# A change to a kernel

A Trainium2 kernel in raw Bass. Each change is traced through the code before it is run; then its result is given, and at the end why.

## The inputs

The reference program's inputs, by name, type and shape:

~~~text
x: float32 [2, 1024, 256]
ctx_1024: float32 [2, 77, 256]
fside_1x16xSxS2_0: float32 [1, 16, 1024, 77]
mask_Bx1x1xS2_ff0: float32 [2, 1, 1, 77]
L0_attn_Wq: float32 [256, 256]
L0_attn_Wk: float32 [256, 256]
L0_attn_Wv: float32 [256, 256]
L0_attn_Wff: float32 [256, 256]
L0_attn_bff: float32 [256]
L0_xattn_Wq: float32 [256, 1024]
L0_xattn_Wk: float32 [256, 1024]
L0_xattn_Wv: float32 [256, 1024]
L0_xattn_Wo: float32 [1024, 256]
L0_xattn_bo: float32 [256]
L0_ffn_ln_g: float32 [256]
L0_ffn_ln_b: float32 [256]
L0_ffn_attn_w: float32 [256, 256]
L0_ffn_attn_b: float32 [256]
L0_ffn_gate_w: float32 [256, 8]
L0_ffn_w1: float32 [8, 256, 1024]
L0_ffn_b1: float32 [8, 1024]
L0_ffn_w2: float32 [8, 1024, 256]
L0_ffn_b2: float32 [8, 256]
L0_ffn_next_w: float32 [256, 256]
L0_ffn_next_b: float32 [256]
L1_attn_adj_rows: int32 [32768]
L1_attn_adj_cols: int32 [32768]
L1_attn_adj_vals: float32 [32768]
L1_attn_wq: float32 [256, 64]
L1_attn_wk: float32 [256, 64]
L1_attn_wv_w: float32 [256, 256]
L1_attn_wv_b: float32 [256]
L1_attn_qkv_w: float32 [256, 1536]
L1_attn_out_w: float32 [512, 256]
L1_attn_out_b: float32 [256]
L1_attn_conv_w: float32 [8, 1, 33, 1]
L1_xattn_Wq: float32 [256, 1024]
L1_xattn_Wk: float32 [256, 1024]
L1_xattn_Wv: float32 [256, 1024]
L1_xattn_Wo: float32 [1024, 256]
L1_ffn_Wg: float32 [8, 256, 256]
L1_ffn_Wu: float32 [8, 256, 256]
L1_ffn_Wd: float32 [8, 256, 256]
L1_ffn_Wr: float32 [256, 8]
L1_ffn_temperature: float32 [1]
~~~

## The kernel

This version passes the check below. Parts that the changes do not touch are left out, as marked.

~~~python
from contextlib import ExitStack
import numpy as np
import concourse.bass as bass
from concourse import mybir
F32 = mybir.dt.float32
F32R = mybir.dt.float32r
BF16 = mybir.dt.bfloat16
I32 = mybir.dt.int32
ALU = mybir.AluOpType
ACT = mybir.ActivationFunctionType
AX = mybir.AxisListType.X
class Signal:
    def __init__(self, sem, raised=0):
        self.sem, self.raised, self.base, self.step = sem, raised, raised, 1
    def up(self):
        self.raised += self.step
        return self.sem, self.step
    def take(self, step):
        self.base, self.step = self.raised, step
# ... lines 20 to 24 left out
    def __init__(self, e, order):
        self.e, self.order, self.passed = e, order, {}
    def wait_ge(self, signal, n):
        self.wait_value(signal, signal.base + n * signal.step)
# ... lines 29 to 32 left out
    def step(self, ins, signal=None):
        signal = signal or self.order
        ins.then_inc(*signal.up())
        self.wait_ge(signal, signal.count)
# ... lines 37 to 40 left out
    def __init__(self, nc, ctx, A):
        self.nc, self.ctx, self.A = nc, ctx, A
        self.idle = [Signal(ctx.enter_context(nc.semaphore(f"s{i}"))) for i in range(150)]
        self.taken = []
        orders = [self.lasting() for _ in range(5)]
        self.pe, self.dve, self.act, self.pool, self.sp = [
            Engine(e, o) for e, o in zip((nc.tensor, nc.vector, nc.scalar, nc.gpsimd, nc.sync), orders)]
        self.orders = orders
        self.ends = []
    def lasting(self, step=1):
        return self.idle.pop(0).take(step)
    def semaphore_for(self, step=1):
# ... lines 53 to 55 left out
    def signals(self, n, step=1):
        return [self.semaphore_for(step) for _ in range(n)]
    def landing(self):
        return self.semaphore_for(16)
# ... lines 60 to 63 left out
    def behind(self, engine):
        for s, value in self.ends:
            engine.wait_value(s, value)
# ... lines 67 to 73 left out
    def sb(self, c, name, shape, dt=F32):
        return c.enter_context(self.nc.sbuf_tensor(name, shape, dt))
def mm(pe, o, l, r, first=True, last=True):
    return pe.e.matmul(o, l, r, start=first, stop=last, skip_group_check=True)
def tt(v, o, a, b, op):
    return v.e.tensor_tensor(o, a, b, op)
def ts(v, o, a, s1, s2, op0, op1):
    if op1 is None:
        return v.e.tensor_scalar(o, a, s1, None, op0)
    return v.e.tensor_scalar(o, a, s1, s2, op0, op1)
def sst(v, o, a, s, b, op0, op1):
    return v.e.scalar_tensor_tensor(out=o, in0=a, scalar=s, in1=b, op0=op0, op1=op1)
def red(v, o, i, op):
    return v.e.tensor_reduce(o, i, AX, op)
def raw(ap):
    return ap.bitcast(F32) if ap.dtype == F32R else ap
def dma(q, o, i):
    return q.e.dma_start(raw(o), raw(i))
def numbered(jobs):
    n, out = {}, {}
    for job in jobs:
        n[job[0]] = out[job] = n.get(job[0], 0) + 1
    return out
class Edges:
# ... lines 98 to 100 left out
    def __init__(self, K, c):
        self.K = K
        nc, sb = K.nc, K.sb
        self.adj = nc.dram_tensor("adj", [1024 * 1024 + 128, 1], F32, kind="Internal").ap()
        self.kdram = nc.dram_tensor("adj_key", [256, 128], F32, kind="Internal").ap()
        self.EE, self.IXE = K.EE, K.IXE
        self.KC = sb(c, "e_KC", [128, 256])
        self.VP = sb(c, "e_VP", [128, 256, 5], BF16)
        self.KR = sb(c, "e_KR", [128, 2, self.NB, 128])
        self.GP = sb(c, "e_GP", [128, 2])
        self.TH = sb(c, "e_TH", [128, 2])
        self.PL = sb(c, "e_PL", [128, 4])
        self.EQ = sb(c, "e_EQ", [128, self.RING, self.NB, 128], BF16)
        self.EP = sb(c, "e_EP", [128, 256, 5])
        self.EF = sb(c, "e_EF", [128, 64])
        self.EA = sb(c, "e_EA", [128, 64])
        self.own = sb(c, "e_own", [128, 1])
        self.zt = sb(c, "e_zt", [128, 256])
        with ExitStack() as early:
            self.ER = sb(early, "e_ER", [128, 2, 128], I32)
            self.EC = sb(early, "e_EC", [128, 2, 128], I32)
            self.EV = sb(early, "e_EV", [128, 2, 128])
            self.EH = sb(early, "e_EH", [128, 2, 128])
            self.EL = sb(early, "e_EL", [128, 2, 128])
            self.EG = sb(early, "e_EG", [128, 2, 128])
        self.edges_in = K.lasting(16)
        self.key_dve, self.key_out, self.turn_pe = K.lasting(), K.lasting(16), K.lasting()
        self.kc_dve, self.vp_dve, self.consts = K.lasting(), K.lasting(), K.lasting()
        self.place_dve, self.power_act = K.lasting(), K.lasting()
        self.keys_in = [K.lasting(16) for _ in range(2)]
        self.equal_pool, self.sum_pe, self.part_act = [K.lasting() for _ in range(3)]
        self.ready_dve, self.zero_pool, self.zero_out = K.lasting(), K.lasting(), K.lasting(16)
        self.added = [K.lasting(16) for _ in range(2)]
        self.sent = 0
# ... lines 135 to 158 left out
        ins = ts(v, self.PL[:, 2:3], self.PL[:, 0:1], 64.0, None, ALU.is_lt, None)
# ... lines 160 to 164 left out
        ins = ts(v, self.PL[:, 2:3], self.PL[:, 2:3], 2.0 ** 100, None, ALU.mult, None)
# ... lines 166 to 183 left out
        ins = ts(v, self.GP[:, 1:2], self.PL[:, 0:1], -log4, 95 * log4, ALU.mult, ALU.add)
# ... lines 185 to 189 left out
    def edges_sp(self, sp):
        A = self.K.A
# ... lines 192 to 248 left out
        for _ in range(n):
# ... lines 250 to 264 left out
def norm_dve(K, v, k, src, dst, var_dve, sd_act, done):
    st = K.stt[:, k % 4, :]
# ... lines 267 to 271 left out
def norm_act(K, s, k, n, var_dve, sd_act):
    st = K.stt[:, k % 4, :]
    s.wait_ge(var_dve, n)
    s.e.activation(st[:, 9:10], st[:, 7:8], ACT.Sqrt, bias=K.epsc[:, 0:1]).then_inc(*sd_act.up())
def stats_dve(K, v, var_dve, sd_act, before):
    SA = K.SA
    for i in range(16):
        before(i)
        ins = v.e.bn_stats(SA[:, i, 0:6], K.X[:, i, :])
    v.step(ins)
    for i in range(16):
        ins = v.e.bn_aggr(SA[:, i, 6:8], SA[:, i, 0:6])
    ins.then_inc(*var_dve.up())
    v.wait_ge(sd_act, var_dve.count)
    v.step(v.e.reciprocal(SA[:, :, 8], SA[:, :, 9]))
def stats_act(K, s, n, var_dve, sd_act):
    s.wait_ge(var_dve, n)
    s.e.activation(K.SA[:, :, 9], K.SA[:, :, 7], ACT.Sqrt, bias=K.epsc[:, 0:1]).then_inc(*sd_act.up())
def standard(K, v, i, dst):
    return v.e.tensor_scalar(dst, K.X[:, i, :], K.SA[:, i, 6:7], K.SA[:, i, 8:9], ALU.subtract, ALU.mult)
def stage_a(K, block):
    A, X, XT, ident, bank = K.A, K.X, K.XT, K.ident, K.bank
    pe, v, s, g, sp = K.pe, K.dve, K.act, K.pool, K.sp
    c = ExitStack()
    sb = K.sb
    NP = 7
    PB = [sb(c, f"a_P{i}", [128, 2, 512]) for i in range(NP)]
# ... lines 299 to 302 left out
    QS = [sb(c, f"a_QS{i}", [128, 2, 1024], F32R) for i in range(3)]
    KS = [sb(c, f"a_KS{i}", [128, 2, 1024], F32R) for i in range(3)]
    HL = K.HL
# ... lines 306 to 308 left out
    WL = [PB[NP - 2 + i][:, 0, :].rearrange("p (k n) -> p k n", k=2) for i in range(2)]
    WP = [sb(c, f"a_{n}", [128, 2, 256]) for n in ("WQ", "WK")]
    WV = sb(c, "a_WV", [128, 2, 256])
# ... lines 312 to 330 left out
    cx_in, ct_pe, ct_act = K.landing(), K.semaphore_for(), K.semaphore_for()
    ou_act, sel_pe, rb_dve, rq_dve, out_pe, out_dve, var_dve, sd_act, norm_done, xn_pe, xn_act = K.signals(11)
# ... lines 333 to 335 left out
    def schedule():
# ... lines 337 to 369 left out
        for i in range(16):
            at(1, i, "bias", i)
        for i in range(8):
            at(8, (9 + 2 * i if i < 4 else 9 + 3 * i), "out", 0, i)
            at(10, 2 * i + 2, "norm", i)
            at(10, 2 * i + 4, "turn", i)
        at(10, 0, "root", 0)
        step = 4
# ... lines 378 to 381 left out
        yield "m", 0
        for j in range(10):
            yield "s", 1, j
            yield from between.get(16 + j, ())
# ... lines 386 to 399 stand in the diff
                    yield "pv", u - 1, 7
# ... lines 401 to 408 stand in the diff
                        yield "spread", u - 1
                    if n == 7:
                        yield "recip", u - 1
                    if n == 11:
                        yield "scale", u - 1
# ... lines 414 to 425 left out
        yield "scale", 15
# ... lines 427 to 429 left out
        for i in range(4, 8):
            yield "out", 1, i
            yield "norm", 4 + i
            yield "turn", 4 + i
        yield "root", 2
        for i in range(12, 16):
            yield "norm", i
            yield "turn", i
    jobs = list(schedule())
    nth = numbered(jobs)
    place, couples, singles = {("edges",): 7}, 0, 0
    for job in jobs:
        if job[0] in ("s", "out") or job[:3] == ("prep", 0, 0) or job == ("scale", 15):
            place[job] = 2 * (couples % 2)
            couples += 1
        elif job[0] in ("st", "xt", "prep", "prep_v", "turn", "ctx", "m") or job[0] == "sums":
# ... lines 446 to 448 left out
    for job in jobs:
# ... lines 450 to 456 left out
    def tensor(_):
# ... lines 458 to 461 left out
        for job in jobs:
# ... lines 463 to 471 left out
            elif kind == "prep":
                b, gi, half, which = a
                W = WP[which]
# ... lines 475 to 479 left out
                mm(pe, bank(bk), W[:, 1, gi * 128:gi * 128 + 128], XT[:, 1, src], False, True).then_inc(*prep_pe.up())
# ... lines 481 to 575 left out
    def vector(_):
# ... lines 577 to 586 left out
        for job in jobs:
            kind, *a = job
            bk = place.get(job)
            if kind == "prep":
                b, gi, half, which = a
                H, L = HL[2 * which], HL[2 * which + 1]
                cols = slice(half * 512, half * 512 + 512)
# ... lines 594 to 623 left out
            elif kind == "scale" and a[0] == 15:
# ... lines 625 to 627 left out
                for h in range(2):
                    cols = slice(256 * h, 256 * h + 256)
# ... lines 630 to 651 left out
    def stack(q, k, part):
# ... lines 653 to 657 left out
        S, parts = ((QS, (0, 1, 0)), (KS, (2, 2, 3)))[part % 2]
# ... lines 659 to 661 left out
    def scalar(_):
        s.wait_ge(eps_pool, 1)
        for job in jobs:
# ... lines 665 to 674 left out
            elif kind == "prep":
                b, gi, half, which = a
                cols = slice(half * 512, half * 512 + 512)
# ... lines 678 to 732 left out
        g.step(g.e.affine_select(out=ident[:, :], in_=ident[:, :], compare_op=ALU.not_equal, fill=1.0, base=0,
                                 pattern=[[-1, 128]], channel_multiplier=1), ident_pool)
# ... lines 735 to 741 left out
        g.step(g.e.affine_select(out=sel[:, :].rearrange("p (a b) -> p a b", a=4),
                                 in_=sel[:, :].rearrange("p (a b) -> p a b", a=4),
                                 compare_op=ALU.not_equal, fill=1.0, base=-16, pattern=[[-32, 4], [0, 32]],
                                 channel_multiplier=1), sel_pool)
        for job in jobs:
# ... lines 747 to 773 left out
        def load(n, W, landed):
            dma(sp, W, A[n].rearrange("(c p) n -> p c n", p=128)).then_inc(*landed.up())
# ... lines 776 to 784 left out
        for job in jobs:
# ... lines 786 to 842 left out
    def __init__(self, K, WQ, WK, WV=None, WO=None):
        self.WQ, self.WK, self.WV, self.WO = WQ, WK, WV, WO
        self.wq_in, self.wk_in, self.wv_in, self.wo_in = [K.lasting(16) for _ in range(4)]
    def load(self, sp, A, which, name):
        if which in "qk":
            W, landed = (self.WQ, self.wq_in) if which == "q" else (self.WK, self.wk_in)
            for k in range(2):
                dma(sp, W[k], A[name][128 * k:128 * k + 128, :]).then_inc(*landed.up())
        else:
            W, landed = (self.WV, self.wv_in) if which == "v" else (self.WO, self.wo_in)
            dma(sp, W, A[name].rearrange("(c p) n -> p c n", p=128)).then_inc(*landed.up())
def stage_ctx(K, block, pre, scale, W, first):
    A, X, XT, CT, bank = K.A, K.X, K.XT, K.CT, K.bank
    pe, v, s, g, sp = K.pe, K.dve, K.act, K.pool, K.sp
    E = K.edges
    c = ExitStack()
    sb = K.sb
# ... lines 860 to 878 left out
    st = sb(c, pre + "st", [128, 2, 3, 16])
# ... lines 880 to 883 left out
    kp_pe, kp_dve, vp_pe, vp_act, wt_pe, wt_dve, wt_act, m_pe, m_dve, m_act = K.signals(10)
    u_pe, u_dve, u_act, s_pe, sub_dve, max_dve, exp_act, p_dve, turn_pe, turn_act = K.signals(10)
    wo_pe, y_dve, yb_dve, bm_pool, xt_pe, xt_act, var_dve, sd_act = K.signals(8)
# ... lines 887 to 891 left out
    def schedule():
        if not first:
            for q in range(3):
                yield "vt", q
            for q in range(4):
                yield "u", 0, q
        for q in range(3):
            yield "k", q
        for q in range(4):
            yield "wt", q
        for k in range(2):
            for q in range(3):
                yield "m", k, q
        for i in range(16 + lag):
            if i < 16:
                yield "scores", i
            if i == 0 and first:
                for q in range(3):
                    yield "vt", q
                for q in range(4):
                    yield "u", 0, q
            if 1 <= i < 17:
                yield "turn", i - 1
            if i < 16:
                yield "exp", i
                yield "soft", i
            if i < 2:
                yield "u", 1, 2 * i
                yield "u", 1, 2 * i + 1
            if 2 <= i < 18:
                yield "out", i - 2
                if not first and i % 4 == 1:
                    yield "norm", (i - 2) // 4
            if i >= lag:
                yield "xt", i - lag
    jobs = list(schedule())
    nth = numbered(jobs)
    place, n = {}, 0
    for job in jobs:
        if job[0] in ("k", "wt", "vt"):
# ... lines 932 to 947 left out
        for job in jobs:
# ... lines 949 to 1054 left out
        for job in jobs:
# ... lines 1056 to 1134 left out
    def scalar(_):
        K.behind(s)
        for job in jobs:
# ... lines 1138 to 1149 left out
            elif kind == "m":
                k, q = a
                s.wait_ge(m_pe, nth[job])
                s.e.copy(*moved(k, q, 1, bk)).then_inc(*m_act.up())
            elif kind == "u":
# ... lines 1155 to 1157 left out
                s.e.copy(*united(nth[job] - 1, 1, bk)).then_inc(*u_act.up())
            elif kind == "exp":
                i, = a
                ss = SS[i % 2]
                if first:
                    s.wait_ge(sub_dve, 3 * (i + 1))
                    s.e.activation(ss[:, :, :], ss[:, :, :], ACT.Exp, scale=scale).then_inc(*exp_act.up())
# ... lines 1165 to 1170 left out
            elif kind == "turn":
# ... lines 1172 to 1179 left out
                s.e.copy(PT[:, i % 2, 8, :], bank(5)[:, 0:128]).then_inc(*turn_act.up())
                s.e.copy(PT[0:80, i % 2, 9, :], bank(5)[0:80, 128:256]).then_inc(*turn_act.up())
            elif kind == "xt":
                i, = a
                s.wait_ge(xt_pe, i + 1)
                s.e.copy(XT[:, :, i * 128:i * 128 + 128], halves(bank(7)[:, 0:256])).then_inc(*xt_act.up())
            elif kind == "norm":
                q, = a
                four = slice(4 * (q % 2), 4 * (q % 2) + 4)
                s.wait_ge(var_dve, q + 1)
                s.e.activation(st8[:, four, 9], st8[:, four, 7], ACT.Sqrt, bias=K.epsc[:, 0:1]).then_inc(*sd_act.up())
    def gpsimd(_):
        K.behind(g)
        for job in jobs:
# ... lines 1194 to 1196 left out
            elif kind == "scores" and not first:
# ... lines 1198 to 1202 left out
                g.step(tt(g, BM[i % 2][:, :, :], FB[:, i % 8, :, :], MB[:, i // 8, :].unsqueeze(1).broadcast_to([128, 16, 77]),
                   ALU.add), bm_pool)
    def sync(_):
        def bias(*tiles):
            for i in tiles:
                dma(sp, FB[:, i, :, :], A["fside_1x16xSxS2_0"][0, :, 128 * i:128 * i + 128, :].rearrange(
                    "h q s -> q h s")).then_inc(*bias_in[i].up())
        K.behind(sp)
        if first:
            dma(sp, K.ZB[:, :], A["L0_xattn_bo"].rearrange("(o d) -> o d", o=1).broadcast_to([128, 256])).then_inc(*bo_in.up())
            W.load(sp, A, "v", "L0_xattn_Wv")
            W.load(sp, A, "o", "L0_xattn_Wo")
        else:
            dma(sp, MB[:, :, :], A["mask_Bx1x1xS2_ff0"].rearrange("b o u s -> (o u) b s").broadcast_to(
                [128, 2, 77])).then_inc(*mask_in.up())
            bias(0, 1)
        for job in jobs:
            kind, *a = job
            if kind == "u":
# ... lines 1222 to 1225 left out
                    UU[:, q, :, :]).then_inc(*u_out[q].up())
                if q == 3:
                    for landed in u_out:
                        sp.wait_ge(landed, b + 1)
                    dma(sp, UO[:, b, 0:9, :], udram[b, 0:1152, :].rearrange("(c p) d -> p c d", p=128)).then_inc(*u_in[b].up())
# ... lines 1231 to 1236 stand in the diff
    A, X, XT, ident, bank = K.A, K.X, K.XT, K.ident, K.bank
    pe, v, s, g, sp = K.pe, K.dve, K.act, K.pool, K.sp
    E = K.edges
    c = ExitStack()
    sb = K.sb
    NP = 5
# ... lines 1243 to 1250 left out
    PB = [sb(c, f"c_P{i}", [128, 2, 512]) for i in range(NP)]
# ... lines 1252 to 1269 left out
    st_pe, st_act, pv_pe, acc_dve, acc_pool, sum_pe, sr_act, rq_dve, rb_dve, ou_act, ot_pool = K.signals(11)
    xv_pe, xv_act, v_pe, v_act, v_dve = K.signals(5)
    wo_pe, wo_dve, var_dve, sd_act, norm_done, xt_pe, xt_act = K.signals(7)
    W = 32
    def direct(w):
        return w % 16 == 15
    def schedule():
# ... lines 1277 to 1280 left out
        for b in range(2):
# ... lines 1282 to 1301 left out
            for w in range(16 * b, 16 * b + 16):
                first = w == 16 * b
# ... lines 1304 to 1364 left out
    jobs = list(schedule())
# ... lines 1366 to 1370 left out
    def tensor(_):
# ... lines 1372 to 1376 left out
        for job in jobs:
# ... lines 1378 to 1414 left out
            elif kind == "st":
# ... lines 1416 to 1418 left out
                cols = slice(kt * 128, kt * 128 + 128)
# ... lines 1420 to 1487 left out
    def vector(_):
        K.behind(v)
        for job in jobs:
            kind, *a = job
            if kind == "prep_k":
                P, half = a
                cols = slice(half * 512, half * 512 + 512)
# ... lines 1495 to 1561 left out
        for job in jobs:
# ... lines 1563 to 1625 left out
        for job in jobs:
# ... lines 1627 to 1648 left out
        def load(name, W, landed):
            dma(sp, W, A[name].rearrange("(c p) n -> p c n", p=128)).then_inc(*landed.up())
        for job in jobs:
# ... lines 1652 to 1686 left out
def row(K, name, n=256):
    return K.A[name].rearrange("(o d) -> o d", o=1).broadcast_to([128, n])
def stage_f(K, block):
    A, X, XT, bank = K.A, K.X, K.XT, K.bank
    pe, v, s, g, sp = K.pe, K.dve, K.act, K.pool, K.sp
    c = ExitStack()
    sb = K.sb
# ... lines 1694 to 1700 left out
    HT = [sb(c, f"f_HT{i}", [128, 8, 256]) for i in range(2)]
# ... lines 1702 to 1704 left out
    CC = sb(c, "f_CC", [128, 84])
# ... lines 1706 to 1708 left out
    cc_pe, cc_dve, var_dve, sd_act, n_dve, nt_pe, nt_act = K.signals(7)
    a_pe, a_dve, at_dve, gt_pe, gt_act = K.signals(5)
    h_pe, h_act, y_pe, y_dve, o_pe, o_dve, gelu_act, sum_dve = K.signals(8)
    x_dve, xt_pe, xt_act, xl_dve = K.signals(4)
# ... lines 1713 to 1868 left out
        def load(name, W, landed):
            dma(sp, W, A[name].rearrange("(c p) n -> p c n", p=128)).then_inc(*landed.up())
# ... lines 1871 to 1889 left out
    def __init__(self, K, c):
        sb = K.sb
        self.WA = sb(c, "d_WA", [128, 2, 1536])
        self.WOUT = sb(c, "d_WOUT", [128, 4, 256])
        self.WVW = sb(c, "d_WVW", [128, 2, 256])
        self.WQK = sb(c, "d_WQK", [128, 2, 128])
        self.TT = sb(c, "d_TT", [128, 8, 160])
        self.VBB = sb(c, "d_VBB", [128, 256])
        self.OBB = sb(c, "d_OBB", [128, 256])
        self.XL = sb(c, "d_XL", [128, 2, 128])
        self.K = K
    def load(self, sp, A, landed):
        for name, W in (("L1_attn_qkv_w", self.WA[:, :, :]), ("L1_attn_wv_w", self.WVW[:, :, :]),
                        ("L1_attn_out_w", self.WOUT[:, :, :]), ("L1_attn_wq", self.WQK[:, :, 0:64]),
                        ("L1_attn_wk", self.WQK[:, :, 64:128])):
            dma(sp, W, A[name].rearrange("(c p) n -> p c n", p=128)).then_inc(*landed.up())
        dma(sp, self.TT[:, :, :], A["conv_toeplitz"]).then_inc(*landed.up())
        dma(sp, self.VBB[:, :], row(self.K, "L1_attn_wv_b")).then_inc(*landed.up())
        dma(sp, self.OBB[:, :], row(self.K, "L1_attn_out_b")).then_inc(*landed.up())
def stage_d(K, block, W1, tiles):
    A, X, XT, bank = K.A, K.X, K.XT, K.bank
    pe, v, s, g, sp = K.pe, K.dve, K.act, K.pool, K.sp
# ... lines 1912 to 1916 left out
    sb = K.sb
# ... lines 1918 to 1938 left out
    WQ, WK, WV, WO = tiles
# ... lines 1940 to 1946 left out
    wt_pe, wt_act, wt_dve, l_pe, l_act, lb_dve, fill_pool, i4_dve, bo_pool = K.signals(9)
    a2_pe, a2s_dve, a2e_act, a2_dve, col_pe, rm_dve, rmt_pe, inv_dve, sc_pe, sc_dve, at_pe, at_dve, z0_dve = K.signals(13)
    xz_pe, xzT_pe, xzT_act, t7_dve, p15_pe, t15_dve, p13_pe, t13_dve, z_pe, zT_pe, z_dve, zT_act = K.signals(12)
# ... lines 1950 to 2005 left out
        for it in range(6):
# ... lines 2007 to 2034 left out
    jobs = list(schedule())
    nth = numbered(jobs)
    place, n = {}, 4
    for job in jobs:
        if job[0] in ("wt", "v", "m", "b", "s3", "t3", "w3", "s1", "t1", "o"):
# ... lines 2040 to 2042 left out
        elif job[0] in ("e", "et", "qk", "adj"):
# ... lines 2044 to 2060 left out
        for job in jobs:
# ... lines 2062 to 2279 left out
        for job in jobs:
# ... lines 2281 to 2418 left out
    def scalar(_):
        K.behind(s)
        for job in jobs:
# ... lines 2422 to 2427 left out
            elif kind == "l":
                w, = a
                s.wait_ge(l_pe, w + 1)
                s.e.activation(LL[w][:, :, :], bank(w).rearrange("p (a n) -> p a n", a=4), ACT.Copy,
                               scale=1.0 / 16 if w else 1.0 / 128).then_inc(*l_act.up())
# ... lines 2433 to 2520 left out
def stage_gate(K, block, EN, VB, al):
    X, XT, SA, bank = K.X, K.XT, K.SA, K.bank
    pe, v, s, g, sp = K.pe, K.dve, K.act, K.pool, K.sp
    c = ExitStack()
    SG = K.sb(c, "d_SG", [128, 4, 256])
    NM = K.sb(c, "d_NM", [128, 8])
    sig_act, sq_act, dif_dve, mul_dve, mul_pool, mix_dve, var_dve, sd_act, rs_dve = K.signals(9)
    x_act, x_dve, xt_pe, xt_act, xt_dve = K.signals(5)
    def mixed(engine, i):
        engine.wait_ge(mul_pool if i % 2 else mul_dve, i // 2 + 1)
    def tensor(_):
        K.behind(pe)
        for i in range(16):
            if i < 8:
                pe.wait_ge(x_act, i + 1)
            else:
                pe.wait_ge(x_dve, i - 7)
# ... lines 2538 to 2541 left out
    def vector(_):
        K.behind(v)
        def roots(k):
            tiles = slice(8 * k, 8 * k + 8)
            v.wait_ge(sd_act, k + 1)
# ... lines 2547 to 2549 left out
        for n in range(19):
            if n < 16:
                sst(v, EN[:, n, :], VB[:, n, :], al[:, 0, n % 8:n % 8 + 1], EN[:, n, :], ALU.mult,
                    ALU.subtract).then_inc(*dif_dve.up())
# ... lines 2554 to 2558 left out
            if 2 <= n < 18:
                i = n - 2
                mixed(v, i)
                sst(v, X[:, i, :], EN[:, i, :], 2.0, X[:, i, :], ALU.mult, ALU.add).then_inc(*mix_dve.up())
            if n > 2:
# ... lines 2564 to 2567 left out
                if i % 8 == 7:
                    ins.then_inc(*var_dve.up())
            if n == 12:
                roots(0)
                sst(v, NM[:, :], SA[:, 0:8, 6], -1.0, SA[:, 0:8, 8], ALU.mult, ALU.mult).then_inc(*rs_dve.up())
        roots(1)
        for i in range(8, 16):
            standard(K, v, i, X[:, i, :]).then_inc(*x_dve.up())
            if i > 9 and i % 2:
                t = i - 2
                v.wait_ge(xt_pe, t + 1)
                v.e.tensor_copy(XT[:, :, t * 128:t * 128 + 128], halves(bank(2 + t % 4)[:, 0:256])).then_inc(*xt_dve.up())
        v.wait_ge(xt_pe, 16)
        v.e.tensor_copy(XT[:, :, 15 * 128:16 * 128], halves(bank(2 + 15 % 4)[:, 0:256])).then_inc(*xt_dve.up())
    def scalar(_):
        K.behind(s)
        for i in range(16):
# ... lines 2585 to 2587 left out
            s.e.activation(sg, VB[:, i, :], ACT.Sigmoid, scale=al[:, 1, i % 8:i % 8 + 1]).then_inc(*sig_act.up())
            s.wait_ge(sig_act, i + 1)
            s.e.activation(sg, sg, ACT.Square).then_inc(*sq_act.up())
        for k in range(2):
            tiles = slice(8 * k, 8 * k + 8)
            s.wait_ge(var_dve, k + 1)
            s.e.activation(SA[:, tiles, 9], SA[:, tiles, 7], ACT.Sqrt, bias=K.epsc[:, 0:1]).then_inc(*sd_act.up())
            if k == 0:
                s.wait_ge(rs_dve, 1)
                for i in range(8):
                    s.e.activation(X[:, i, :], X[:, i, :], ACT.Identity, bias=NM[:, i:i + 1],
                                   scale=SA[:, i, 8:9]).then_inc(*x_act.up())
# ... lines 2600 to 2604 left out
    def turned(i):
        s.wait_ge(xt_pe, i + 1)
        s.e.copy(XT[:, :, i * 128:i * 128 + 128], halves(bank(2 + i % 4)[:, 0:256])).then_inc(*xt_act.up())
    def gpsimd(_):
        K.behind(g)
        for i in range(1, 16, 2):
            g.wait_ge(sq_act, i + 1)
            g.wait_ge(dif_dve, i + 1)
            g.step(tt(g, EN[:, i, :], EN[:, i, :], SG[:, i % 4, :], ALU.mult), mul_pool)
    def sync(_):
# ... lines 2615 to 2712 stand in the diff
        summed = v.mark(red(v, rs[:, 0, :], r3("w"), ALU.add))
# ... lines 2714 to 2725 stand in the diff
        v.step(ts(v, rs[:, 0, :], rs[:, 0, :], 1e-8, None, ALU.is_lt, None))
        pick = rs[:, 0, :].unsqueeze(2).broadcast_to([128, 16, 8])
        tt(v, r3("fb"), r3("fb"), pick, ALU.mult)
        v.step(tt(v, r3("z"), r3("w"), pick, ALU.mult))
# ... lines 2730 to 2781 stand in the diff
        g.step(g.e.affine_select(out=LT[:, :, :], in_=LT[:, :, :], compare_op=ALU.is_ge, fill=1.0, base=0, pattern=[[-1, 8], [1, 8]],
# ... lines 2783 to 2798 stand in the diff
    K.run(block, tensor, vector, scalar, gpsimd, sync)
    c.close()
def build(nc, A, out):
    with ExitStack() as ctx:
        K = Kernel(nc, ctx, A)
        PS = ctx.enter_context(nc.psum_tensor("PS", [128, 4096], F32))
        K.bank = lambda i, n=1: PS[:, 512 * i:512 * (i + n)]
        K.X = K.sb(ctx, "X", [128, 16, 256])
        K.XT = K.sb(ctx, "XT", [128, 2, 2048])
        K.ident = K.sb(ctx, "ident", [128, 128])
        K.epsc = K.sb(ctx, "epsc", [128, 1])
        K.onesf = K.sb(ctx, "onesf", [128, 128])
        K.ZB = K.sb(ctx, "ZB", [128, 256])
        K.stt = K.sb(ctx, "stt", [128, 4, 16])
        K.LS = K.sb(ctx, "LS", [128, 4, 256])
        K.SA = K.sb(ctx, "SA", [128, 16, 10])
        K.CT = K.sb(ctx, "CT", [128, 2, 154])
        K.EE = K.sb(ctx, "e_EE", [128, 256])
        K.IXE = K.sb(ctx, "e_IX", [128, 256], I32)
        parts = ExitStack()
        K.HL = [K.sb(parts, f"a_{n}", [128, 1024], F32R) for n in ("QH", "QL", "KH", "KL")]
        QH, QL, KH, KL = [t[:, :].bitcast(F32) for t in K.HL]
        K.W0 = Weights(K, (QH, QL), (KH, KL))
        ectx = ExitStack()
        K.edges = Edges(K, ectx)
        with nc.Block() as block:
            stage_a(K, block)
            ectx.close()
            K.W0.WV = K.sb(parts, "b_WV", [128, 2, 1024])[:, :, :]
            K.W0.WO = K.sb(parts, "b_WO", [128, 8, 256])[:, :, :]
            stage_ctx(K, block, "b_", 0.125, K.W0, True)
            stage_c(K, block)
            parts.close()
            last = ExitStack()
# ... lines 2833 to 2846 stand in the diff
    import concourse.bacc as _bacc
    from concourse.bass_utils import run_bass_kernel_spmd as _run
    nc = _bacc.Bacc("TRN2", target_bir_lowering=False, num_devices=1)
    arrays, A = {}, {}
    for name in inputs:
        if name in _UNUSED:
            continue
        if name == "L1_attn_conv_w":
# ... lines 2855 to 2860 left out
            A["conv_toeplitz"] = nc.dram_tensor("in_conv", a.shape, F32, kind="ExternalInput").ap()
# ... lines 2862 to 2870 left out
        A[key] = nc.dram_tensor(f"in_{key}", a.shape, mybir.dt.from_np(a.dtype), kind="ExternalInput").ap()
# ... lines 2872 to 2875 left out
~~~

## The check

Each version is built for the chip and then run in the instruction-level simulator with its race detector on. The run must end, and the outputs must be finite and agree with the reference within bounds. A version can fail by a data race, a semaphore race, a deadlock, NaN or inf, wrong values, a read of memory that it has not written, or a refusal by the build. The simulator fills memory that was never written with NaN and refuses most reads of bytes that still belong to an earlier tile.

## Change 1, to the kernel above

~~~diff
--- before.py
+++ after.py
@@ -386,14 +386,13 @@
         for u in range(16):
             for n in range(16):
                 yield "st", u, n, 0
-                if n % 2 == 0:
-                    yield "st", u, n, 1
                 if n < 6 and u + 1 < 16:
                     yield "s", u + 1, n + 10
                 if n >= 6 and u + 2 < 16:
                     yield "s", u + 2, n - 6
                 if n == 5 and u + 1 < 16:
                     yield "row", u + 1
+                yield "st", u, n, 1
                 if n == 8 and u + 1 < 16:
                     yield "m", u + 1
                 if n == 1 and u:
@@ -401,8 +400,6 @@
                     yield "turn_ou", u - 1
                 if n > 1 and n % 2:
                     yield "pv", u, n // 2 - 1
-                if n % 2:
-                    yield "st", u, n, 1
                 yield from late.get((u, n), ())
                 if u:
                     if n == 3:
@@ -1231,6 +1228,12 @@
                     dma(sp, UO[0:80, b, 9, :], udram[b, 1152:1232, :]).then_inc(*u_in[b].up())
                     if not first:
                         bias(*((4, 5, 6, 7) if b else (2, 3)))
+        if not first:
+            sp.wait_ge(wt_pe, 4)
+            sp.wait_ge(kp_pe, 3)
+            K.experts.load_router(sp, A)
+            for e in range(2):
+                K.experts.load(sp, A, e)
     K.run(block, tensor, vector, scalar, gpsimd, sync)
     c.close()
 def stage_c(K, block):
@@ -2615,98 +2618,119 @@
         K.behind(sp)
     K.run(block, tensor, vector, scalar, gpsimd, sync)
     c.close()
+class Experts:
+    def __init__(self, K, tiles):
+        WQ, WK, WV, WO = [t[:, :, :].rearrange("p a n -> p (a n)") for t in tiles]
+        self.raw = [t[:, 0:1536].rearrange("p (w k n) -> p w k n", w=3, k=2) for t in (WQ, WK)]
+        self.WR = WQ[:, 1536:1552].rearrange("p (k n) -> p k n", k=2)
+        self.TE = WQ[:, 1552:1554]
+        self.SL = WV[:, 0:1024].rearrange("p (i n) -> p i n", i=2)
+        self.PR = [t.rearrange("p (i n) -> p i n", i=2) for t in (WV[:, 1024:2048], WO[:, 0:1024])]
+        self.R8 = WO[:, 1024:2048].rearrange("p (a b c) -> p a b c", a=16, b=8)
+        self.w_in = [K.lasting(16) for _ in range(2)]
+        self.wr_in = K.lasting(16)
+    def load(self, sp, A, e):
+        for w, n in enumerate(("L1_ffn_Wg", "L1_ffn_Wu", "L1_ffn_Wd")):
+            dma(sp, self.raw[e % 2][:, w, :, :], A[n][e].rearrange("(c p) n -> p c n", p=128)).then_inc(*self.w_in[e % 2].up())
+    def load_router(self, sp, A):
+        dma(sp, self.WR, A["L1_ffn_Wr"].rearrange("(c p) n -> p c n", p=128)).then_inc(*self.wr_in.up())
+        dma(sp, self.TE[:, 0:1],
+            A["L1_ffn_temperature"].rearrange("(o d) -> o d", o=1).broadcast_to([128, 1])).then_inc(*self.wr_in.up())
 def stage_h(K, block, out):
-    A, X, XT, bank = K.A, K.X, K.XT, K.bank
+    A, X, XT, SA, bank = K.A, K.X, K.XT, K.SA, K.bank
     pe, v, s, g, sp = K.pe, K.dve, K.act, K.pool, K.sp
+    Q = K.experts
     c = ExitStack()
     sb = K.sb
-    WG = [sb(c, f"h_WG{i}", [128, 2, 256]) for i in range(2)]
-    WU = [sb(c, f"h_WU{i}", [128, 2, 256]) for i in range(2)]
-    WD = [sb(c, f"h_WD{i}", [128, 2, 256]) for i in range(2)]
-    XH = sb(c, "h_XH", [128, 2, 2048], F32R)
-    XLo = sb(c, "h_XL", [128, 2, 2048], F32R)
-    WH = [sb(c, f"h_WH{i}", [128, 2, 2, 256], F32R) for i in range(2)]
-    WL = [sb(c, f"h_WL{i}", [128, 2, 2, 256], F32R) for i in range(2)]
-    WR = sb(c, "h_WR", [128, 2, 8])
-    TE = sb(c, "h_TE", [128, 2])
+    WH = sb(c, "h_WH", [128, 8, 3, 2, 256], F32R)
+    WL = sb(c, "h_WL", [128, 8, 3, 2, 256], F32R)
+    XH = [sb(c, f"h_XH{i}", [128, 2, 512], F32R) for i in range(2)]
+    XLo = [sb(c, f"h_XL{i}", [128, 2, 512], F32R) for i in range(2)]
+    HH = [sb(c, f"h_HH{i}", [128, 2, 512], F32R) for i in range(2)]
+    HL = [sb(c, f"h_HL{i}", [128, 2, 512], F32R) for i in range(2)]
     R = {n: sb(c, "h_" + n, [128, 16, 8]) for n in ("inh", "dist", "w", "fb", "z", "rank")}
-    R8 = [sb(c, f"h_R8{i}", [128, 16, 8, 8]) for i in range(2)]
+    R8 = [Q.R8, K.LS[:, :, :].rearrange("p a (b c d) -> p (a b) c d", b=4, c=8)]
     LT = sb(c, "h_LT", [128, 8, 8])
     rs = sb(c, "h_rs", [128, 2, 16])
-    SL = sb(c, "h_SL", [128, 2, 512])
-    HT = [sb(c, f"h_HT{i}", [128, 2, 512]) for i in range(2)]
-    wr_in, te_in, out_in = [K.landing() for _ in range(3)]
-    w_in = [K.landing() for _ in range(2)]
+    NM = sb(c, "h_NM", [128, 4])
+    SL, PR, TE, WR = Q.SL, Q.PR, Q.TE, Q.WR
+    out_in = K.landing()
     wh_act, wl_dve, xh_act, xl_dve, lt_pool, r_pe, z_dve, inh_act = K.signals(8)
     cen_dve, abs_act, w_act, fb_act, route_dve = K.signals(5)
-    up_pe, silu_act, ht_dve, down_pe, acc_dve, var_dve, sd_act, x_dve = K.signals(8)
+    up_pe, silu_act, pr_dve, hh_act, hl_dve, down_pe, acc_dve = K.signals(7)
+    var_dve, sd_act, nm_dve, x_dve, x_act = K.signals(5)
     CENTER, LOWER, UPPER = float(np.exp(-1.0)), float(0.5 - np.log(4.0 / 3.0)), 0.5
-    jobs = [(e, tb) for e in range(8) for tb in range(4)]
+    def schedule():
+        yield "split_w", 0, 0
+        yield "split_x", 0
+        yield "split_w", 0, 1
+        yield "route",
+        for n in range(33):
+            tb, e = divmod(n, 8)
+            if n < 32:
+                yield "up", n
+                if n == 0:
+                    yield "split_w", 0, 2
+                if n == 1:
+                    yield "weigh",
+            if n:
+                yield "down", n - 1
+            if n < 7:
+                for w in range(3):
+                    yield "split_w", n + 1, w
+            if e == 5 and tb < 3:
+                yield "split_x", tb + 1
+            if n == 26:
+                yield "norm", 0
+        yield "norm", 1
+    jobs = list(schedule())
+    split = {job: n for n, job in enumerate([job for job in jobs if job[0] == "split_w"], 1)}
     def r3(n):
         return R[n][:, :, :]
     def tensor(_):
         K.behind(pe)
-        pe.wait_ge(wr_in, 1)
-        for i in range(16):
-            for k in range(2):
-                ins = mm(pe, bank(7)[:, 8 * i:8 * i + 8], XT[:, k, 128 * i:128 * i + 128], WR[:, k, :], k == 0, k == 1)
-        ins.then_inc(*r_pe.up())
-        for n in range(33):
-            if n < 32:
-                e, tb = jobs[n]
+        for job in jobs:
+            kind, *a = job
+            if kind == "route":
+                pe.wait_ge(Q.wr_in, 2)
+                for i in range(16):
+                    for k in range(2):
+                        ins = mm(pe, bank(7)[:, 8 * i:8 * i + 8], XT[:, k, 128 * i:128 * i + 128], WR[:, k, :], k == 0, k == 1)
+                ins.then_inc(*r_pe.up())
+            elif kind == "up":
+                n, = a
+                tb, e = divmod(n, 8)
                 for i in range(2):
                     for w in range(2):
                         bk = w + 2 * i
-                        pe.wait_ge(wl_dve, 2 * (e + 1))
+                        pe.wait_ge(wl_dve, split["split_w", e, w])
                         pe.wait_ge(xl_dve, tb + 1)
                         if n:
-                            pe.wait_ge(ht_dve if w else silu_act, 2 * n - 1 + i)
+                            pe.wait_ge(pr_dve if w else silu_act, 2 * n - 1 + i)
                         parts = [(W, x, k) for k in range(2) for W, x in ((WH, XH), (WL, XH), (WH, XLo))]
                         for q, (W, x, k) in enumerate(parts):
-                            ins = mm(pe, bank(bk), W[e % 2][:, w, k, 128 * i:128 * i + 128], x[:, k, 512 * tb:512 * tb + 512],
-                                     q == 0, q == 5)
+                            ins = mm(pe, bank(bk), W[:, e, w, k, 128 * i:128 * i + 128], x[tb % 2][:, k, :], q == 0, q == 5)
                         ins.then_inc(*up_pe.up())
-            if n:
-                e, tb = jobs[n - 1]
+            elif kind == "down":
+                n, = a
+                tb, e = divmod(n, 8)
+                pe.wait_ge(wl_dve, split["split_w", e, 2])
+                pe.wait_ge(hl_dve, 2 * (n + 1))
                 for i in range(4):
-                    pe.wait_ge(ht_dve, 2 * n)
-                    if n > 1:
-                        pe.wait_ge(acc_dve, 4 * (n - 2) + i + 1)
+                    if n:
+                        pe.wait_ge(acc_dve, 4 * (n - 1) + i + 1)
                     elif i == 3:
                         pe.wait_ge(z_dve, 1)
-                    for k in range(2):
-                        ins = mm(pe, bank(4 + i)[:, 0:256], HT[(n - 1) % 2][:, k, 128 * i:128 * i + 128], WD[e % 2][:, k, :],
-                                 k == 0, k == 1)
+                    parts = [(h, W, k) for k in range(2) for h, W in ((HH, WH), (HH, WL), (HL, WH))]
+                    for q, (h, W, k) in enumerate(parts):
+                        ins = mm(pe, bank(4 + i)[:, 0:256], h[n % 2][:, k, 128 * i:128 * i + 128], W[:, e, 2, k, :], q == 0, q == 5)
                     ins.then_inc(*down_pe.up())
-    def split_dve(e):
-        for i, W in ((0, WG), (1, WU)):
-            v.wait_ge(wh_act, 2 * e + i + 1)
-            tt(v, WL[e % 2][:, i, :, :], W[e % 2][:, :, :], WH[e % 2][:, i, :, :].bitcast(F32), ALU.subtract).then_inc(*wl_dve.up())
-    def split_act(e):
-        for i, W in ((0, WG), (1, WU)):
-            s.wait_ge(w_in[e % 2], 3 * (e // 2 + 1))
-            if e > 1:
-                s.wait_ge(up_pe, 16 * (e - 1))
-            s.e.copy(WH[e % 2][:, i, :, :], W[e % 2][:, :, :]).then_inc(*wh_act.up())
     def share(n, k):
         v.step(red(v, rs[:, k, :], r3(n), ALU.add))
         v.step(ts(v, rs[:, k, :], rs[:, k, :], 1e-8, None, ALU.max, None))
         v.step(v.e.reciprocal(rs[:, k, :], rs[:, k, :]))
         return tt(v, r3(n), r3(n), rs[:, k, :].unsqueeze(2).broadcast_to([128, 16, 8]), ALU.mult)
-    def vector(_):
-        K.behind(v)
-        split_dve(0)
-        for tb in range(4):
-            cols = slice(512 * tb, 512 * tb + 512)
-            v.wait_ge(xh_act, tb + 1)
-            tt(v, XLo[:, :, cols], XT[:, :, cols], XH[:, :, cols].bitcast(F32), ALU.subtract).then_inc(*xl_dve.up())
-        v.wait_ge(te_in, 1)
-        v.step(v.e.reciprocal(TE[:, 1:2], TE[:, 0:1]))
-        v.wait_ge(r_pe, 1)
-        ts(v, r3("z"), bank(7)[:, 0:128].rearrange("p (a n) -> p a n", n=8), TE[:, 1:2], None, ALU.mult,
-           None).then_inc(*z_dve.up())
-        v.wait_ge(inh_act, 1)
-        ts(v, r3("dist"), r3("inh"), CENTER, None, ALU.subtract, None).then_inc(*cen_dve.up())
+    def weigh_dve():
         v.wait_ge(w_act, 1)
         v.step(sst(v, r3("w"), r3("inh"), LOWER, r3("w"), ALU.is_ge, ALU.mult))
         v.step(sst(v, r3("w"), r3("inh"), UPPER, r3("w"), ALU.is_le, ALU.mult))
@@ -2714,12 +2738,12 @@
         a = R["fb"][:, :, :].unsqueeze(2).broadcast_to([128, 16, 8, 8])
         b_ = R["fb"][:, :, :].unsqueeze(3).broadcast_to([128, 16, 8, 8])
         v.wait_ge(fb_act, 1)
-        tt(v, R8[0][:, :, :, :], a, b_, ALU.is_gt)
-        v.step(tt(v, R8[1][:, :, :, :], a, b_, ALU.is_equal))
+        tt(v, R8[0], a, b_, ALU.is_gt)
+        v.step(tt(v, R8[1], a, b_, ALU.is_equal))
         v.wait_ge(lt_pool, 1)
-        v.step(tt(v, R8[1][:, :, :, :], R8[1][:, :, :, :], LT[:, :, :].unsqueeze(1).broadcast_to([128, 16, 8, 8]), ALU.mult))
-        v.step(tt(v, R8[0][:, :, :, :], R8[0][:, :, :, :], R8[1][:, :, :, :], ALU.add))
-        v.step(red(v, r3("rank"), R8[0][:, :, :, :], ALU.add))
+        v.step(tt(v, R8[1], R8[1], LT[:, :, :].unsqueeze(1).broadcast_to([128, 16, 8, 8]), ALU.mult))
+        v.step(tt(v, R8[0], R8[0], R8[1], ALU.add))
+        v.step(red(v, r3("rank"), R8[0], ALU.add))
         v.step(sst(v, r3("fb"), r3("rank"), 2.0, r3("fb"), ALU.is_lt, ALU.mult))
         v.step(share("fb", 1))
         v.wait_ge(v.order, summed)
@@ -2730,52 +2754,116 @@
         v.step(tt(v, r3("w"), r3("w"), r3("z"), ALU.subtract))
         v.step(tt(v, r3("w"), r3("w"), r3("fb"), ALU.add))
         share("w", 0).then_inc(*route_dve.up())
-        for n in range(33):
-            if n < 32:
+    def tiles_of(k):
+        return range(12, 16) if k else range(12)
+    def vector(_):
+        K.behind(v)
+        for job in jobs:
+            kind, *a = job
+            if kind == "split_w":
+                e, w = a
+                v.wait_ge(wh_act, split[job])
+                tt(v, WL[:, e, w, :, :], Q.raw[e % 2][:, w, :, :], WH[:, e, w, :, :].bitcast(F32),
+                   ALU.subtract).then_inc(*wl_dve.up())
+            elif kind == "split_x":
+                tb, = a
+                v.wait_ge(xh_act, tb + 1)
+                tt(v, XLo[tb % 2][:, :, :], XT[:, :, 512 * tb:512 * tb + 512], XH[tb % 2][:, :, :].bitcast(F32),
+                   ALU.subtract).then_inc(*xl_dve.up())
+            elif kind == "route":
+                v.wait_ge(Q.wr_in, 2)
+                v.step(v.e.reciprocal(TE[:, 1:2], TE[:, 0:1]))
+                v.wait_ge(r_pe, 1)
+                ts(v, r3("z"), bank(7)[:, 0:128].rearrange("p (a n) -> p a n", n=8), TE[:, 1:2], None, ALU.mult,
+                   None).then_inc(*z_dve.up())
+                v.wait_ge(inh_act, 1)
+                ts(v, r3("dist"), r3("inh"), CENTER, None, ALU.subtract, None).then_inc(*cen_dve.up())
+            elif kind == "weigh":
+                weigh_dve()
+            elif kind == "up":
+                n, = a
                 for i in range(2):
                     v.wait_ge(silu_act, 2 * n + i + 1)
                     v.wait_ge(up_pe, 4 * n + 2 * i + 2)
                     if n > 1:
-                        v.wait_ge(down_pe, 4 * (n - 1))
-                    tt(v, HT[n % 2][:, i, :], bank(1 + 2 * i), SL[:, i, :], ALU.mult).then_inc(*ht_dve.up())
-            if n % 4 == 1 and n // 4 + 1 < 8:
-                split_dve(n // 4 + 1)
-            if n:
-                e, tb = jobs[n - 1]
+                        v.wait_ge(hh_act, 2 * (n - 1))
+                    tt(v, PR[n % 2][:, i, :], bank(1 + 2 * i), SL[:, i, :], ALU.mult).then_inc(*pr_dve.up())
+                for i in range(2):
+                    v.wait_ge(hh_act, 2 * n + i + 1)
+                    tt(v, HL[n % 2][:, i, :], PR[n % 2][:, i, :], HH[n % 2][:, i, :].bitcast(F32),
+                       ALU.subtract).then_inc(*hl_dve.up())
+            elif kind == "down":
+                n, = a
+                tb, e = divmod(n, 8)
                 v.wait_ge(route_dve, 1)
                 for i in range(4):
                     t = 4 * tb + i
-                    v.wait_ge(down_pe, 4 * (n - 1) + i + 1)
-                    if n > 4:
-                        v.wait_ge(acc_dve, 4 * (n - 5) + i + 1)
+                    v.wait_ge(down_pe, 4 * n + i + 1)
+                    if e:
+                        v.wait_ge(acc_dve, 4 * (n - 1) + i + 1)
                     sst(v, X[:, t, :], bank(4 + i)[:, 0:256], R["w"][:, t, e:e + 1], X[:, t, :], ALU.mult,
                         ALU.add).then_inc(*acc_dve.up())
-        v.wait_ge(acc_dve, 128)
-        stats_dve(K, v, var_dve, sd_act, lambda i: None)
-        for i in range(16):
-            standard(K, v, i, X[:, i, :]).then_inc(*x_dve.up())
+            elif kind == "norm":
+                k, = a
+                tiles = tiles_of(k)
+                for i in tiles:
+                    v.wait_ge(acc_dve, 128 if k else 96)
+                    ins = v.e.bn_stats(SA[:, i, 0:6], X[:, i, :])
+                v.step(ins)
+                for i in tiles:
+                    ins = v.e.bn_aggr(SA[:, i, 6:8], SA[:, i, 0:6])
+                ins.then_inc(*var_dve.up())
+                v.wait_ge(sd_act, k + 1)
+                v.step(v.e.reciprocal(SA[:, tiles.start:tiles.stop, 8], SA[:, tiles.start:tiles.stop, 9]))
+                if k:
+                    sst(v, NM[:, :], SA[:, 12:16, 6], -1.0, SA[:, 12:16, 8], ALU.mult, ALU.mult).then_inc(*nm_dve.up())
+                for i in tiles:
+                    if not k or i % 2 == 0:
+                        standard(K, v, i, X[:, i, :]).then_inc(*x_dve.up())
     def scalar(_):
         K.behind(s)
-        split_act(0)
-        for tb in range(4):
-            cols = slice(512 * tb, 512 * tb + 512)
-            s.e.copy(XH[:, :, cols], XT[:, :, cols]).then_inc(*xh_act.up())
-        s.wait_ge(z_dve, 1)
-        s.e.activation(r3("inh"), r3("z"), ACT.Sigmoid).then_inc(*inh_act.up())
-        s.wait_ge(cen_dve, 1)
-        s.e.activation(r3("dist"), r3("dist"), ACT.Abs).then_inc(*abs_act.up())
-        s.wait_ge(abs_act, 1)
-        s.e.activation(r3("w"), r3("dist"), ACT.Exp, scale=-1.0 / 0.1).then_inc(*w_act.up())
-        s.e.activation(r3("fb"), r3("dist"), ACT.Exp, scale=-1.0 / 0.3).then_inc(*fb_act.up())
-        for n in range(32):
-            for i in range(2):
-                s.wait_ge(up_pe, 4 * n + 2 * i + 1)
-                if n:
-                    s.wait_ge(ht_dve, 2 * (n - 1) + i + 1)
-                s.e.activation(SL[:, i, :], bank(2 * i), ACT.Silu).then_inc(*silu_act.up())
-            if n % 4 == 1 and n // 4 + 1 < 8:
-                split_act(n // 4 + 1)
-        stats_act(K, s, 1, var_dve, sd_act)
+        for job in jobs:
+            kind, *a = job
+            if kind == "split_w":
+                e, w = a
+                s.wait_ge(Q.w_in[e % 2], 3 * (e // 2) + w + 1)
+                s.e.copy(WH[:, e, w, :, :], Q.raw[e % 2][:, w, :, :]).then_inc(*wh_act.up())
+            elif kind == "split_x":
+                tb, = a
+                if tb > 1:
+                    s.wait_ge(up_pe, 32 * (tb - 1))
+                s.e.copy(XH[tb % 2][:, :, :], XT[:, :, 512 * tb:512 * tb + 512]).then_inc(*xh_act.up())
+            elif kind == "route":
+                s.wait_ge(z_dve, 1)
+                s.e.activation(r3("inh"), r3("z"), ACT.Sigmoid).then_inc(*inh_act.up())
+                s.wait_ge(cen_dve, 1)
+                s.e.activation(r3("dist"), r3("dist"), ACT.Abs).then_inc(*abs_act.up())
+                s.wait_ge(abs_act, 1)
+                s.e.activation(r3("w"), r3("dist"), ACT.Exp, scale=-1.0 / 0.1).then_inc(*w_act.up())
+                s.e.activation(r3("fb"), r3("dist"), ACT.Exp, scale=-1.0 / 0.3).then_inc(*fb_act.up())
+            elif kind == "up":
+                n, = a
+                for i in range(2):
+                    s.wait_ge(up_pe, 4 * n + 2 * i + 1)
+                    if n:
+                        s.wait_ge(pr_dve, 2 * (n - 1) + i + 1)
+                    s.e.activation(SL[:, i, :], bank(2 * i), ACT.Silu).then_inc(*silu_act.up())
+                for i in range(2):
+                    s.wait_ge(pr_dve, 2 * n + i + 1)
+                    if n > 1:
+                        s.wait_ge(down_pe, 4 * (n - 1))
+                    s.e.copy(HH[n % 2][:, i, :], PR[n % 2][:, i, :]).then_inc(*hh_act.up())
+            elif kind == "norm":
+                k, = a
+                tiles = tiles_of(k)
+                s.wait_ge(var_dve, k + 1)
+                s.e.activation(SA[:, tiles.start:tiles.stop, 9], SA[:, tiles.start:tiles.stop, 7], ACT.Sqrt,
+                               bias=K.epsc[:, 0:1]).then_inc(*sd_act.up())
+                if k:
+                    s.wait_ge(nm_dve, 1)
+                    for i in (13, 15):
+                        s.e.activation(X[:, i, :], X[:, i, :], ACT.Identity, bias=NM[:, i - 12:i - 11],
+                                       scale=SA[:, i, 8:9]).then_inc(*x_act.up())
     def gpsimd(_):
         K.behind(g)
         g.step(g.e.memset(LT[:, :, :], 0.0))
@@ -2783,16 +2871,13 @@
                           channel_multiplier=0), lt_pool)
     def sync(_):
         K.behind(sp)
-        dma(sp, WR[:, :, :], A["L1_ffn_Wr"].rearrange("(c p) n -> p c n", p=128)).then_inc(*wr_in.up())
-        dma(sp, TE[:, 0:1], A["L1_ffn_temperature"].rearrange("(o d) -> o d", o=1).broadcast_to([128, 1])).then_inc(*te_in.up())
-        for e in range(8):
-            if e > 1:
-                sp.wait_ge(down_pe, 16 * (e - 1))
-                sp.wait_ge(wl_dve, 2 * (e - 1))
-            for n, W in (("L1_ffn_Wg", WG), ("L1_ffn_Wu", WU), ("L1_ffn_Wd", WD)):
-                dma(sp, W[e % 2][:, :, :], A[n][e].rearrange("(c p) n -> p c n", p=128)).then_inc(*w_in[e % 2].up())
+        for e in range(2, 8):
+            sp.wait_ge(wl_dve, split["split_w", e - 2, 2])
+            Q.load(sp, A, e)
         for i in range(4):
-            sp.wait_ge(x_dve, 4 * (i + 1))
+            sp.wait_ge(x_dve, 4 * (i + 1) if i < 3 else 14)
+            if i == 3:
+                sp.wait_ge(x_act, 2)
             dma(sp, out.rearrange("b (t p) d -> p (b t) d", p=128)[:, 4 * i:4 * i + 4, :],
                 X[:, 4 * i:4 * i + 4, :]).then_inc(*out_in.up())
         sp.wait_ge(out_in, 4)
@@ -2833,14 +2918,15 @@
             WQ, WK, WV = [K.sb(last, "g_" + n, [128, 2, 1024]) for n in ("WQ", "WK", "WV")]
             WO = K.sb(last, "g_WO", [128, 8, 256])
             W1 = Weights(K, (WQ[:, 0, :], WQ[:, 1, :]), (WK[:, 0, :], WK[:, 1, :]), WV[:, :, :], WO[:, :, :])
+            K.experts = Experts(K, (WQ, WK, WV, WO))
             ahead = ExitStack()
             K.ahead = Ahead(K, ahead)
             stage_f(K, block)
             stage_d(K, block, W1, (WQ, WK, WV, WO))
             ahead.close()
             stage_ctx(K, block, "g_", 1.0, W1, False)
+            stage_h(K, block, out)
             last.close()
-            stage_h(K, block, out)
 _T = {"L0_attn_Wq": "L0_attn_WqT", "L0_attn_Wk": "L0_attn_WkT", "L0_attn_Wv": "L0_attn_WvT", "L0_attn_Wff": "L0_attn_WffT"}
 _UNUSED = ("L0_ffn_gate_w",)
 def kernel(**inputs):
~~~

### Trace

1. The diff, in order.
 - `stage_a.schedule`: `("st", u, n, 1)` now comes after the "s" and "row" yields for every n. Places and counts follow job order.
 - `stage_ctx.sync`, when `not first`: waits on `wt_pe` 4 and `kp_pe` 3, then router and expert 0 and 1 loads into WQ/WK.
 - New `Experts`: views over WQ, WK, WV, WO, plus `w_in[2]` and `wr_in`.
 - `stage_h` tiles: WH/WL hold all 8 experts, XH/XLo/HH/HL are rings of two, `R8[1]` is K.LS.
 - `stage_h` jobs: token block outer, expert inner. The down projection is split, the norm is in two parts, and the banks stay 0-3, 4-7 and 7.
 - `stage_h.sync`: reloads for experts 2 to 7, and a new final `x_dve`/`x_act` wait.
 - `build`: `last` stays open through `stage_h`.

2. `stage_a`. For each u and n, both "st" jobs are still yielded once, in the order (n,0), (n,1). Places and ordinals are recomputed from `jobs`. For n=3 the new order is st(3,0), s(u+1,13), st(3,1), then `pv(u, 0)`; formerly st(3,1) followed pv. The "pv" at n needs st of pairs up to `n // 2 - 1`, so those are earlier in both orders. The bank and wait bodies are left out, so nothing printed gives a fault or closes this fully.

3. Views. WQ and WK flatten to 2048 columns. `raw` takes 0:1536 = 3*2*256, WR takes 1536:1552 and TE takes 1552:1554. SL is WV 0:1024, PR[0] is WV 1024:2048, PR[1] is WO 0:1024, and R8[0] is WO 1024:2048 = 16*8*8. K.LS has 4*256 = 1024 columns, split as 4 by (4, 8, 8). All are disjoint and the right size.

4. Does the early load overwrite WQ or WK while the context stage reads them? The loads stand after sync's job loop. That loop waits on the landing of the "u", 1 parts, and in the schedule those matmuls follow every "k" and "wt". The Trainium skill's TensorE page says that matmuls complete in program order, so the reads through TensorE are over. The new waits on `wt_pe` and `kp_pe` say the same directly. Any alias in lines 860 to 878 is left out.

5. Space, per partition in bytes. Global: X 16384, XT 16384, ident 512, epsc 4, onesf 512, ZB 1024, stt 256, LS 4096, SA 640, CT 1232, EE 1024, IXE 1024 = 43092. `last`: 4*8192 = 32768. `stage_h`: WH and WL 2*49152 = 98304; XH, XLo, HH, HL 8*4096 = 32768; R 3072; LT 256; rs 128; NM 16 = 134544. The sum is 210404. The SBUF page gives about 208 KiB usable, leaving about 2,400. Rounding epsc and CT to 32 bytes adds 44. It fits unless the builder reserves more.

6. Split counts. `split` is (0,0)=1, (0,1)=2, (0,2)=3, (1,0)=4, up to (7,2)=24. ACT and DVE take these jobs in that order, one increment each. `up` n=0 waits `wl_dve` 1 and 2, and down 0 waits 3. `up` n=8 has e=0 again, with WH kept for the whole stage. Reload of e=2 waits `wl_dve` 3, so both raw readers of expert 0 are done: the subtract has completed and its `wh_act` wait covers the copy. Is there a cycle? split(2,0) comes after down 0 and needs only SP's load, which needs split(0,2), an earlier job. No cycle.

7. Rings.
 - n=0: silu uses `up_pe` 1 and 3, the product writes PR[0] (`pr_dve` 1, 2), the copy gives HH[0] (`hh_act` 1, 2), then HL[0] and `hl_dve` 2, for which down 0 waits.
 - n=9: HH[1] is rewritten after `down_pe` 32, meaning downs 0 to 7, so its reader down 7 is done. PR[1] is rewritten after `hh_act` 16; DVE's own HL read of step 7 is done too, since PE's down 7 waits `hl_dve` 16 and DVE waits `down_pe` 32 in its down 7 job, before up 9.
 - HL[1] follows `hh_act` 19, which ACT raised after that same down wait.
 - n=31: `down_pe` 120 is downs 0 to 29, which PE issues before up 31.
 These close.

8. XH: `split_x` 2 is issued at n=13 and waits `up_pe` 32, the ups 0 to 7, the last readers of XH[0] and XLo[0]. `split_x` 3 is issued at n=21 and waits 64, the ups to 15. This closes. Bank 7: down 0 at i=3 waits `z_dve` 1, so the router result has been read.

9. Norm. At n=26 the job follows down 25; 96 in `acc_dve` is downs 0 to 23, all of tiles 0 to 11. Downs 26 on touch tiles 12 to 15 only. The first part gives 12 in `x_dve`; the second gives tiles 12 and 14 on DVE, making 14, and 13 and 15 on ACT, making `x_act` 2. ACT's read of NM waits `nm_dve`, and bn_aggr results are ordered through `var_dve`, `sd_act` and the step. The output waits match.

10. Weight landing. `load` issues three DMAs in a row on one semaphore: `.then_inc(*self.w_in[e % 2].up())` for w = 0, 1, 2. Nothing between them waits. The reader now has
 `s.wait_ge(Q.w_in[e % 2], 3 * (e // 2) + w + 1)`.
 For e=0, w=0 that is value 16, with three DMAs that can add up to 48. Do completions come in issue order? The Trainium skill's DMA page, under why a DMA increments its semaphore by 16, says each of up to 16 SDMA engines adds its own +1 as its share lands, and warns that with two DMAs in flight on one semaphore, a wait for the first's count can pass early because the later one's increments fill it. It also says completion is not FIFO per issuing engine.

11. Trip e=2 inside the stage. The semaphore stands at 48 after expert 0. SP issues Wg, Wu and Wd with nothing between, all toward `w_in[0]`. ACT's split(2,0) waits 3*1+0+1 = 4, or 64. Any 16 of the 48 coming increments meet it, some perhaps from Wu or Wd, and then `s.e.copy(WH[:, 2, 0...], Q.raw[0][:, 0...])` reads Wg unproved. split(2,1) waits 80, with the same fault. Only w=2 waits the full 96. The removed code waited `3 * (e // 2 + 1)`, the whole batch, for each copy.

12. Does another wait order them? The copy of w=0 has no other wait on the load, and SP never waits on `w_in`. Experts 0 and 1 were issued in the context stage; if `K.behind` covered them all they would be settled, but its recorded ends are partly left out. For e=2 to 7 the load is issued within `stage_h`, after `K.behind`, so that cannot help. The pair on `wr_in` is awaited at the full 2, which is sound.

13. Weighing. The partial waits on `w_in` hold on every schedule as ambiguous waits: different increments can meet them. The raw weight read would also be a data race, but it follows from the semaphore fault. Remaining doubts are the tight space and the left-out stage_a bodies, both weaker. The forecast is that the check reports a semaphore race on `w_in` at split of w=0 or w=1.

Verdict before the run: it fails with a semaphore race (chance of passing: 12 in 100).

### Result

The version failed with a semaphore race.

~~~text
SemaphoreRace: Activation (I-26077) waits for semaphore $151 s51 >= 17, which can be met by SP (I-23242) (incremented it to 17) and also by SP (I-23244) (incremented it to 49): on hardware the wait may pass after either.
~~~

## Trying a fix

Step 10 found this. From a base of 1, Activation's 17 on s51 is `w_in` at count 1, first matrix of expert 0 or 1; SP's 17 and 49 are `load`'s first and third increments. Each copy must await the whole batch, so no semaphore is added.

~~~diff
--- before.py
+++ after.py
@@ -2827,5 +2827,5 @@
             if kind == "split_w":
                 e, w = a
-                s.wait_ge(Q.w_in[e % 2], 3 * (e // 2) + w + 1)
+                s.wait_ge(Q.w_in[e % 2], 3 * (e // 2 + 1))
                 s.e.copy(WH[:, e, w, :, :], Q.raw[e % 2][:, w, :, :]).then_inc(*wh_act.up())
             elif kind == "split_x":
~~~

Counts become 3, 6, 9 and 12, which need every increment issued so far. A later batch waits for `wl_dve` of `split["split_w", e - 2, 2]`, which follows these ACT waits, so its increments are ordered after them. All three loads are issued before any copy needs them, so no cycle arises, and no space or semaphore is added. The left-out `stage_a` bodies could still hide a second fault; that risk seems small. Chance of passing: 88 in 100.

The patched version passed the check.

The run confirms that waiting for the whole batch removes the race; it also passed space and the rest of the check, but not on a chip. It cures the fault: each raw weight matrix has landed before ACT copies it. Given up is the overlap of the w = 0 and w = 1 copies with the landing of the later matrices. The "must" of the try holds only while the three DMAs share one semaphore: a semaphore for each matrix, awaited at `e // 2 + 1`, would also be sound and would keep a wait per matrix. No other printed wait needs the same mending; `wr_in` is awaited at its full 2.

## Why change 1 failed

The rule comes from the message and from the Trainium skill's DMA page: DMAs in flight on one semaphore can fill each other's count, and completion is not FIFO per issuing engine. Before the change, the wait of `3 * (e // 2 + 1)` before each copy protected these lines. With the partial waits a chip could copy raw weights not yet landed (not run).

The trace in hindsight. The forecast was right. Steps 10 and 11 decided it, from the partial wait and three unseparated DMAs. Step 10 is false in "For e=0, w=0 that is value 16": `wait_ge` adds the base, and the message shows 17. If `w_in[0]` also has base 1, step 11's 48, 64, 80 and 96 would be 49, 65, 81 and 97; the argument stands. Step 11 followed expert 2, while the message names a wait of a first trip. Step 12 left `K.behind` open because its lines are partly left out; the result shows it did not settle the early loads. The patched version settles the space doubt of step 5 and, for the check, the left-out stage_a bodies of step 2.

To carry over. When a change turns a wait for a whole batch of DMAs on one semaphore into a wait per DMA, check that each increment which a wait does not count is ordered after that wait or after the increments that it counts. Where it is not, wait for the whole batch, with the next batch ordered after that wait, or give each DMA a semaphore of its own.
